# A change to a kernel

A Trainium2 kernel in raw Bass for eight cores. Each change is traced through the code before it is run; then its result is given, and at the end why.

## The inputs

From the reference program:

~~~python
kernel_name = 'mk_recurrent_d1_jaxref_2048_e0c6b1'
~~~

The reference program's inputs, by name, type and shape, before any split over the cores:

~~~text
L0_attn_feat_patch: float32 [8, 2048, 2048]
L0_attn_ln_w: float32 [2048]
L0_attn_ln_b: float32 [2048]
L0_attn_in_proj_W: float32 [96, 2048]
L0_attn_conv_w: float32 [96, 1, 3]
L0_attn_conv_b: float32 [96]
L0_attn_x_proj_W: float32 [38, 96]
L0_attn_dt_proj_W: float32 [96, 6]
L0_attn_dt_proj_b: float32 [96]
L0_attn_A_log: float32 [96, 16]
L0_attn_D_param: float32 [96]
L0_attn_out_proj_W: float32 [2048, 96]
L0_ffn_w1: float32 [5632, 2048]
L0_ffn_w2: float32 [2048, 5632]
L0_ffn_w3: float32 [5632, 2048]
~~~

## The kernel

This version passes the check below. Parts that the changes do not touch are left out, as marked.

~~~python
import numpy as np
from contextlib import ExitStack
import concourse.bass as bass
import concourse.mybir as mybir
from concourse.bass_utils import run_bass_kernel_spmd
F32 = mybir.dt.float32
BF16 = mybir.dt.bfloat16
I16 = mybir.dt.int16
F8 = mybir.dt.float8e4
AF = mybir.ActivationFunctionType
ALU = mybir.AluOpType
AXX = mybir.AxisListType.X
L = 2048
C = 2048
H = 5632
D = 96
NST = 16
RK = 6
EPS = 1e-5
NT = L // 128
NCC = C // 128
HB = 512
NHB = H // HB
NK2 = H // 128
EARLY = 5
WN = float(H * C)
NSTG = 4
# ... lines 28 to 33 stand in the diff
U3 = len(UNITS)
for _hb in range(EARLY, NHB):
    for _t in range(NT):
        UNITS += [("a", _hb, _t), ("b", _hb, _t)]
NU = len(UNITS)
UI = {u: i for i, u in enumerate(UNITS)}
# ... lines 40 to 60 stand in the diff
    _put(D1, ("d", "1", 0, _q))
_m3 = [("m", "3", b, q) for b in range(1, NHB) for q in range(4)]
_m3 += [("d", "3", 0, q) for q in range(4)]
_q1 = [("q", "1", hb, q) for hb in range(1, EARLY) for q in range(4)]
_free = [u for u in range(75) if not (u % 16 in (2, 5, 8, 11) and u < 64)]
_pick = {_free[(i * (len(_free) - 1)) // 43] for i in range(44)}
for _u in range(75):
    if _u % 16 in (2, 5, 8, 11) and _u < 64:
        _put(AFTER[_u], _q1.pop(0))
    elif _u in _pick:
        _put(AFTER[_u], _m3.pop(0))
U_SUM3 = 75
U_FIN3 = 77
U_QD3 = 77
# ... lines 75 to 86 stand in the diff
for _hb in range(EARLY, NHB):
    _q = [("q", m, _hb + 1, q) for m in "13" for q in range(4)] if _hb + 1 < NHB else []
    for _t in range(NT):
        _w = AFTER[UI[("b", _hb, _t)]]
        if _q and _t in (0, 1, 3, 4, 6, 7, 9, 10):
            _put(_w, _q.pop(0))
        if _hb < EARLY + 3:
            _n = 1 if _m2 and _t < 15 else 0
            for _ in range(_n):
                _put(_w, _m2.pop(0))
        elif _hb < NHB - 1:
            _n = 1 if _t >= 1 and len(_q2) > (30 if _hb == NHB - 3 else 15) else 0
            for _ in range(_n):
                _put(_w, _q2.pop(0))
        elif 1 <= _t <= 8:
            for _ in range(2):
                if _q2:
# ... lines 104 to 116 stand in the diff
MPASS["1"] = _n
for _p in D1:
    _n += 1
    PASS_DONE[_p] = _n
    QORD[_p] = len(QORD)
for _u in range(NU):
    for _p in AFTER[_u]:
# ... lines 124 to 131 left out
    if _u == U_QD3:
        for _p in D3:
            _n += 1
            PASS_DONE[_p] = _n
            QORD[_p] = len(QORD)
# ... lines 137 to 145 stand in the diff
SPILL_P = {QPIECE[("2", k, 0)]: k for k in SPILL}
SPILL_SLOT = {s: [p for p in SPILL_P if p % NSTG == s] for s in range(NSTG)}
def qx_home(k):
# ... lines 149 to 156 stand in the diff
EXP_AT = {}
for _s in range(2 * NST):
    _u = U_SC0 + SCD * _s - 2
    if _u >= U3 - 2 and (_s - (U3 - U_SC0) // SCD) % 2 == 1:
        _u -= SCD
    EXP_AT.setdefault(_u, []).append(_s)
def build_core_program():
    nc = bass.Bass("TRN2", target_bir_lowering=False)
    dr = {}
    def din(name, shp, dt=F32, kind="ExternalInput"):
        dr[name] = nc.dram_tensor(name, list(shp), dt, kind=kind).ap()
    din("x", (L, C))
# ... lines 169 to 175 stand in the diff
    din("Alog", (D, NST))
    din("Dp", (D, 1))
    din("convw", (D, 3))
    din("convb", (D, 1))
    din("dtb", (D, 1))
    din("lnw", (128, NCC))
    din("lnb", (128, NCC))
    din("out", (L, C), kind="ExternalOutput")
    din("h_scr", (L, H), kind="Internal")
# ... lines 185 to 189 left out
    SB = lambda n, shp, dt=F32: es.enter_context(nc.sbuf_tensor(n, list(shp), dt))
    SEM = lambda n: es.enter_context(nc.semaphore(n))
    qx = SB("qx", (128, NT * C), BF16)
    wq = SB("wq", (128, 4 * 8192), F8)
    stg = SB("stg", (128, NSTG * 2048))
    i16 = SB("i16", (128, 2 * 2048), I16)
    sh = SB("sh", (128, 6 * HB))
    yb = SB("yb", (D, L))
    at = SB("at", (128, 46 * 256))
    ident = SB("ident", (128, 128))
# ... lines 200 to 215 stand in the diff
    r12c = SB("r12c", (128, NT))
    axc = SB("axc", (128, NT))
    tc1 = SB("tc1", (128, NT))
    szc = SB("szc", (128, NT))
    sxi = SB("sxi", (128, NT))
    sx1 = SB("sx1", (128, NT))
    sx3 = SB("sx3", (128, NT))
    hsq = SB("hsq", (128, NT))
    hsd = SB("hsd", (128, NT))
    hst = SB("hst", (128, 2 * NT))
    th = SB("th", (128, 16))
    convw_c = lambda j: sm[0:D, j:j + 1]
    convb_c = sm[0:D, 3:4]
    dtb_c = sm[0:D, 4:5]
    Dp_c = sm[0:D, 5:6]
    bvec_c = sm[0:D, 6:7]
    one_c = sm[0:D, 7:8]
    eps_c = sm[:, 8:9]
    eps2_c = sm[:, 9:10]
    carry_c = sm[0:D, 10:11]
# ... lines 236 to 240 left out
    def mcol(p):
        kind, m, b, q = PIECES[p]
        i = WS[m] * NK2 + (b if m == "2" else 4 * b + q)
# ... lines 244 to 250 stand in the diff
    qbb = lambda t: sh[:, (t % 3) * 1024:(t % 3 + 1) * 1024].bitcast(BF16)
    dump = i16[:, 0:2048].bitcast(BF16)
    stg_s = lambda p: stg[:, (p % NSTG) * 2048:(p % NSTG + 1) * 2048]
# ... lines 254 to 262 stand in the diff
    dA = lambda s: at[0:D, 16 * KB + (s % 3) * HL:16 * KB + (s % 3 + 1) * HL]
# ... lines 264 to 271 stand in the diff
    HT = [at2[:, 0:NK2 * 128], wq2[:, 8192:8192 + NK2 * 128]]
    outproj_sb = at[0:D, 11 * KB:19 * KB]
    qx8 = qx[:].bitcast(F8)
    def w2c(k):
        if k < N_AT:
            return at8[:, 19 * 1024 + k * 2048:19 * 1024 + (k + 1) * 2048]
        if k < N_AT + N_WQ:
            i = k - N_AT
# ... lines 280 to 282 left out
    xo = lambda t: wqf[:, (t % 2) * 2048:(t % 2 + 1) * 2048]
    gg = lambda v: sh[:, (v % 3) * HB:(v % 3 + 1) * HB]
    rr = lambda v: sh[:, (3 + v % 3) * HB:(4 + v % 3) * HB]
# ... lines 286 to 297 stand in the diff
    s_zt = SEM("s_zt")
    s_zev = SEM("s_zev")
    s_qt = SEM("s_qt")
    s_qev = SEM("s_qev")
    s_ip = SEM("s_ip")
    s_ipe = SEM("s_ipe")
# ... lines 304 to 318 stand in the diff
    s_pje = SEM("s_pje")
    s_bcs = SEM("s_bcs")
    s_sp = SEM("s_sp")
    s_du = SEM("s_du")
# ... lines 323 to 339 left out
    NCST = 10
    def bank_wait(eng, i):
# ... lines 342 to 346 left out
        elif UNITS[k][0] == "a":
            eng.wait_ge(s_ea, AORD[UNITS[k]] + 1)
        else:
            eng.wait_ge(s_eb, BORD[UNITS[k]] + 1)
    blk_ctx = nc.Block("main")
# ... lines 352 to 365 stand in the diff
            elif o < NP:
                sy.wait_ge(s_pc, PASS_DONE[o])
            else:
                sy.wait_ge(s_pc, PASS_END + (o - NP) + 1)
        def load_piece(p):
            kind, m, b, q = PIECES[p]
            if p >= NSTG:
                slot_wait(p - NSTG)
            src = dr["w2T"][b] if m == "2" else wsrc[m][b, q]
            sy.dma_start(out=stg_s(p), in_=src).then_inc(s_stg[p % NSTG], 16)
        def load_h(t, j):
            n = 4 * t + j
# ... lines 378 to 385 stand in the diff
        def turn_h(t, j):
            n = 4 * t + j
            sy.wait_ge(s_q2, NQ + n + 1)
            if t >= 2 and j == 0:
                sy.wait_ge(s_mf, 4 * (t - 2) + 4)
            sy.dma_start_transpose(
# ... lines 392 to 394 left out
            ).then_inc(s_ht[n % 2], 16)
        def load_x(t):
            if t >= 2:
# ... lines 398 to 406 stand in the diff
            for p in AFTER[u]:
                load_piece(p)
            kind, hb, t = UNITS[u]
            if u == U3 + 64:
                sy.wait_ge(s_ya, 2 * NST)
                sy.dma_start(out=outproj_sb, in_=dr["outprojT"][:]).then_inc(s_op, 16)
            if kind == "b" and hb == NHB - 1 and t >= 8:
# ... lines 414 to 421 left out
        sy.wait_ge(s_mm, NU)
# ... lines 423 to 431 left out
                    if t + 2 < NT:
                        load_h(t + 2, j)
        for i in range(2):
# ... lines 435 to 443 stand in the diff
        g.drain()
        g.tensor_single_scalar(ident[:], iob, 0.0, ALU.is_equal)
# ... lines 446 to 454 stand in the diff
            g.wait_ge(s_zt, 4 * (t - 4) + 4)
# ... lines 456 to 468 stand in the diff
                g.wait_ge(s_bcs, 16)
                g.wait_ge(s_du, 1)
            if s >= 2:
                g.wait_ge(s_yp, s - 1)
                g.wait_ge(s_ya, s - 1)
            g.dma_start(out=Bn(s), in_=dr["bc_scr"][n:n + 1, half(s)]
                        .to_broadcast([D, HL])).then_inc(s_bl[s % 2], 16)
            g.dma_start(out=Cn(s), in_=dr["bc_scr"][NST + n:NST + n + 1, half(s)]
                        .to_broadcast([D, HL])).then_inc(s_cl[s % 2], 16)
        def add_y(s):
            g.wait_ge(s_yp, s + 1)
            g.tensor_tensor(yb[:, half(s)], yb[:, half(s)], Cn(s), ALU.add
# ... lines 481 to 505 stand in the diff
                g.tensor_tensor(Bn(s), Bn(s), du[:, half(s)], ALU.mult
                                ).then_inc(s_bm, 1)
                if s >= 1:
                    add_y(s - 1)
                if s + 1 < 2 * NST:
                    load_bc(s + 1)
            if u == U_SC0 + SCD * 2 * NST:
                add_y(2 * NST - 1)
            if u >= 1:
                for p in AFTER[u - 1]:
                    if p in SPILL_P:
                        g.wait_ge(s_q2, QORD[p] + 1)
                        g.dma_start(out=dr["w2q_scr"][SPILL_P[p]], in_=stg8(p)
                                    ).then_inc(s_w2s[p % NSTG], 16)
            if kind == "b" and hb == NHB - 1 and t == 0:
                for i in range(NSTG):
                    g.wait_ge(s_w2s[i], 16 * len(SPILL_SLOT[i]))
# ... lines 523 to 528 stand in the diff
                                    ).then_inc(s_w2l, 16)
        for v in range(4 * NT):
            t, cb = v // 4, v % 4
            g.wait_ge(s_ev, v + 1)
            g.dma_start(out=dr["out"][t * 128:(t + 1) * 128, cb * 512:(cb + 1) * 512],
# ... lines 534 to 544 stand in the diff
                    pe.wait_ge(s_fold, 1)
                if g >= 2:
                    pe.wait_ge(s_ipe, g - 1)
            pe.wait_ge(s_zev, 16 * g + 12 + b + 1)
            for c in range(4 * b, 4 * b + 4):
                ins = pe.matmul(ps[6 + g % 2][0:D, :], inproj_sb[:, c * D:(c + 1) * D],
                                zT[:, c, :], start=(c == 0), stop=(c == NCC - 1))
            ins.then_inc(s_ip, 1)
        def turn_q(t):
            pe.wait_ge(s_qb, t + 1)
            for b in range(2):
# ... lines 556 to 558 left out
                for c in range(8):
                    ins = pe.transpose(bk[:, c * 128:(c + 1) * 128],
                                       qbb(t)[:, (8 * b + c) * 128:(8 * b + c + 1) * 128],
                                       identb[:])
                ins.then_inc(s_qt, 1)
        pe.wait_ge(s_gset, 1)
        for t in range(NT):
            pe.wait_ge(s_zn, t + 1)
            for b in range(4):
                if t % 4 == 0 and t > 0:
                    in_proj(t // 4 - 1, b)
                if t >= 1:
                    pe.wait_ge(s_zev, 4 * (t - 1) + b + 1)
                for c in range(4):
                    cc = 4 * b + c
                    ins = pe.transpose(ps[b][:, c * 128:(c + 1) * 128],
                                       xt(t)[:, cc * 128:(cc + 1) * 128], ident[:])
# ... lines 576 to 581 stand in the diff
        def mean_total(i, m):
            pe.wait_ge(s_msum, i)
            pe.matmul(ps[6][:, 0:1], onesm[:], wcol(m), start=True, stop=True
# ... lines 585 to 588 left out
        pe.wait_ge(s_zev, 4 * NT)
        for u in range(NU):
            kind, hb, t = UNITS[u]
            m = "1" if kind == "a" else "3"
            bank_wait(pe, u)
            for c in range(NCC):
                if t == 0 and c % 4 == 0:
                    pe.wait_ge(s_q2, QORD[QPIECE[(m, hb, c // 4)]] + 1)
                ins = pe.matmul(bank(u)[:], qx[:, t * C + c * 128:t * C + (c + 1) * 128],
                                wq_s((m, hb))[:, c * HB:(c + 1) * HB],
                                start=(c == 0), stop=(c == NCC - 1))
            ins.then_inc(s_mm, 1)
            if U_PJ <= u < U_PJ + 4:
                j = u - U_PJ
                cols = slice(j * 512, (j + 1) * 512)
                if j == 0:
# ... lines 605 to 626 stand in the diff
        for v in range(4 * NT):
            t, cb = v // 4, v % 4
            cols = slice(cb * 512, (cb + 1) * 512)
# ... lines 630 to 633 left out
            pe.matmul(ps[6 + v % 2][:], yb[:, t * 128:(t + 1) * 128], outproj_sb[:, cols],
# ... lines 635 to 639 left out
            if v == 0:
                pe.wait_ge(s_q2, NQ)
                pe.wait_ge(s_w2l, 16 * N_SP)
            for k in range(NK2):
                ins = pe.matmul(bank(NU + v)[:], HT[t % 2][:, k * 128:(k + 1) * 128],
                                w2c(k)[:, cols], start=(k == 0), stop=(k == NK2 - 1))
# ... lines 646 to 666 stand in the diff
            v.drain()
            v.tensor_scalar(axc[:, c1], axc[:, c1], tc1[:, c1], EPS, ALU.mult, ALU.max)
            v.drain()
            v.reciprocal(szc[:, c1], axc[:, c1])
            v.tensor_single_scalar(sxi[:, c1], axc[:, c1], 1.0 / 127.0, ALU.mult)
            v.drain()
            v.tensor_scalar(szc[:, c1], szc[:, c1], tc1[:, c1], 127.0, ALU.mult, ALU.mult)
            v.drain()
            if t >= 3:
                v.wait_ge(s_qt, 2 * (t - 3) + 2)
# ... lines 677 to 708 stand in the diff
            if m == "2":
                v.tensor_single_scalar(w2h_c, winv(m), 1.0 / 127.0, ALU.mult)
            else:
                v.tensor_single_scalar((sx1 if m == "1" else sx3)[:], sxi[:], winv(m),
                                       ALU.mult)
            v.reciprocal(wscale(m), winv(m))
            v.drain()
            v.tensor_copy(th[:, 10:11], wscale(m)).then_inc(s_thr, 1)
        def dual_sum(p):
            v.wait_ge(s_stg[p % NSTG], 16 * (p // NSTG + 1))
            v.tensor_reduce(mcol(p), stg_s(p), AXX, ALU.add, apply_absolute_value=True)
        def clip_piece(p):
            kind, m, b, q = PIECES[p]
            n = QORD[p]
            v.wait_ge(s_pc, PASS_DONE[p])
            if m == "2":
                dst = stg8(p) if p in SPILL_P else w2c(b)
                if b == 0:
                    v.wait_ge(s_ya, 2 * NST)
                if b in QX_DIR:
                    v.wait_ge(s_mm, UI[("b", NHB - 1, qx_home(b)[0])] + 1)
            else:
                dst = wq_s((m, b))[:, q * 2048:(q + 1) * 2048]
                i = WIDX[(m, b)]
# ... lines 733 to 739 stand in the diff
            c1 = slice(t, t + 1)
            mx = hst[:, t:t + 1]
            v.drain()
            v.tensor_reduce(mx, hmx[:, t * NHB:(t + 1) * NHB], AXX, ALU.max)
            v.drain()
            v.tensor_scalar(mx, mx, sx3[:, c1], EPS, ALU.mult, ALU.max)
            v.drain()
            v.reciprocal(hst[:, NT + t:NT + t + 1], mx)
            v.tensor_single_scalar(hsd[:, c1], mx, w2h_c, ALU.mult)
            v.drain()
            v.tensor_scalar(hsq[:, c1], hst[:, NT + t:NT + t + 1], sx3[:, c1], 127.0,
                            ALU.mult, ALU.mult).then_inc(s_hc, 1)
        def h_cast(n):
# ... lines 753 to 778 stand in the diff
                        h_cast(t - 10)
            if u >= 1:
                for p in AFTER[u - 1]:
                    if PIECES[p][0] == "q":
                        clip_piece(p)
                    elif PIECES[p][0] == "d":
                        dual_sum(p)
            if u == U_QD3 + 1:
# ... lines 787 to 811 stand in the diff
                v.tensor_single_scalar(spt[:, j * 512:(j + 1) * 512], ps[6 + j % 2][0:D, :],
                                       dtb_c, ALU.add).then_inc(s_pje, 1)
            if u == U_DU:
# ... lines 815 to 823 stand in the diff
                v.wait_ge(s_ex, s + 1)
                v.drain()
                v.tensor_tensor_scan(Bn(s), dA(s), Bn(s), 0.0 if s % 2 == 0 else carry_c,
                                     ALU.mult, ALU.add).then_inc(s_sc, 1)
                v.drain()
                if s % 2 == 0:
                    v.tensor_copy(carry_c, Bn(s)[:, HL - 1:HL])
                v.wait_ge(s_cl[s % 2], 16 * (s // 2 + 1))
                v.tensor_tensor(Cn(s), Bn(s), Cn(s), ALU.mult).then_inc(s_yp, 1)
        for n in (6, 7):
            h_cast(n)
        for w in range(4 * NT):
            t, cb = w // 4, w % 4
            c1 = slice(t, t + 1)
            cols = slice(cb * 512, (cb + 1) * 512)
# ... lines 839 to 847 stand in the diff
            v.drain()
            v.wait_ge(s_g, w + 1)
            v.tensor_tensor(rr(w), rr(w), gg(w), ALU.mult)
            v.drain()
            v.tensor_tensor(xo(t)[:, cols], rr(w), xo(t)[:, cols], ALU.add).then_inc(s_ev, 1)
            if 1 <= t < NT - 1 and cb in (0, 1):
                for j in (2 * cb, 2 * cb + 1):
                    h_cast(4 * (t + 1) + j)
    @blk.scalar
# ... lines 857 to 874 stand in the diff
                sc.activation(qx[:, t * C + b * 1024:t * C + (b + 1) * 1024],
                              ps[4 + b][:].bitcast(BF16), AF.Copy).then_inc(s_qev, 1)
        def sum_piece(p):
            sc.wait_ge(s_stg[p % NSTG], 16 * (p // NSTG + 1))
            sc.activation(stg_s(p), stg_s(p), AF.Abs, accum_out=mcol(p)).then_inc(s_pc, 1)
        def scale_piece(p):
            n = QORD[p]
            sc.wait_ge(s_stg[p % NSTG], 16 * (p // NSTG + 1))
# ... lines 883 to 886 left out
        def h_piece(n):
            t = n // 4
            p = NP + n
            sc.wait_ge(s_stg[p % NSTG], 16 * (p // NSTG + 1))
# ... lines 891 to 893 left out
                sc.wait_ge(s_ht[n % 2], 16 * ((n - 2) // 2 + 1))
            else:
# ... lines 896 to 909 stand in the diff
        for p in D1:
            scale_piece(p)
        for u in range(NU):
            kind, hb, t = UNITS[u]
            if u == U2B:
                sc.preload_act_table_set("exp_and_others")
            if u == U3:
                sc.preload_act_table_set("silu_and_others")
# ... lines 918 to 929 stand in the diff
                for s in EXP_AT[u]:
                    if s == 0:
                        sc.wait_ge(s_du, 1)
                    if s >= 3:
                        sc.wait_ge(s_sc, s - 2)
                    sc.activation(dA(s), delta[:, half(s)], AF.Exp,
                                  scale=A_sb[:, s // 2:s // 2 + 1]).then_inc(s_ex, 1)
                if u >= U3:
                    sc.preload_act_table_set("silu_and_others")
            for p in AFTER[u]:
                if PIECES[p][0] == "m":
                    sum_piece(p)
                elif PIECES[p][0] == "q":
# ... lines 943 to 958 stand in the diff
                sc.activation(spt, spt, AF.Abs)
                sc.activation(A_sb[:], A_sb[:], AF.Copy, scale=-1.0)
                sc.drain()
                sc.activation(spt, spt, AF.Exp, scale=-1.0)
                sc.drain()
                sc.activation(spt, spt, AF.Ln, bias=one_c).then_inc(s_sp, 1)
                sc.preload_act_table_set("silu_and_others")
            if kind == "b" and hb == NHB - 1 and t >= 9:
                h_piece(t - 9)
        h_piece(7)
        for w in range(4 * NT):
            t, cb = w // 4, w % 4
            sc.wait_ge(s_mf, w + 1)
            if w == 0:
                sc.wait_ge(s_eb, NT * NHB)
            if w >= 3:
                sc.wait_ge(s_ev, w - 2)
            sc.activation(gg(w), bank(NU + w)[:], AF.Silu, scale=hsd[:, t:t + 1]
                          ).then_inc(s_g, 1)
            if 1 <= t < NT - 1 and cb in (0, 1):
# ... lines 979 to 988 left out
def kernel(L0_attn_feat_patch, L0_attn_ln_w, L0_attn_ln_b, L0_attn_in_proj_W,
# ... lines 990 to 992 left out
    f32 = lambda a: np.ascontiguousarray(np.asarray(a), dtype=np.float32)
    x = f32(L0_attn_feat_patch)
    def blocks(w):
        w = f32(w).reshape(NHB, HB, 4, 4, 128).transpose(0, 2, 4, 3, 1)
        return np.ascontiguousarray(w).reshape(NHB, 4, 128, 4 * HB)
    shared = {
# ... lines 999 to 1007 stand in the diff
        "convw": f32(L0_attn_conv_w).reshape(D, 3),
        "convb": f32(L0_attn_conv_b).reshape(D, 1),
        "dtb": f32(L0_attn_dt_proj_b).reshape(D, 1),
        "lnw": np.ascontiguousarray(f32(L0_attn_ln_w).reshape(NCC, 128).T),
        "lnb": np.ascontiguousarray(f32(L0_attn_ln_b).reshape(NCC, 128).T),
# ... lines 1013 to 1022 left out
~~~

## The check

Each version is built for the chip and then run in the instruction-level simulator with its race detector on. The run must end, and the outputs must be finite and agree with the reference within bounds. A version can fail by a data race, a semaphore race, a deadlock, NaN or inf, wrong values, a read of memory that it has not written, or a refusal by the build. The simulator fills memory that was never written with NaN and refuses most reads of bytes that still belong to an earlier tile.

## Change 1, to the kernel above

~~~diff
--- before.py
+++ after.py
@@ -28,6 +28,7 @@
 HP = H // 4
 HL = L // 2
 NB = 6
+NG = 7
 UNITS = [("a", hb, t) for hb in range(EARLY) for t in range(NT)]
 U2B = len(UNITS)
 UNITS += [("b", hb, t) for hb in range(EARLY) for t in range(NT)]
@@ -40,21 +41,27 @@
 AORD = {u: i for i, u in enumerate([x for x in UNITS if x[0] == "a"])}
 BORD = {u: i for i, u in enumerate([x for x in UNITS if x[0] == "b"])}
 NEARLY = EARLY * NT
+def gslot_a(j):
+    return j if j < NEARLY else NEARLY + j
+def gslot_b(k):
+    return NEARLY + k
+def nload(g):
+    return len(range(NEARLY + (g - NEARLY) % NG, g + 1, NG))
 WBLK = [("1", hb) for hb in range(EARLY)] + [("3", hb) for hb in range(EARLY)]
 for _hb in range(EARLY, NHB):
     WBLK += [("1", _hb), ("3", _hb)]
 WIDX = {b: i for i, b in enumerate(WBLK)}
 def end_unit(b):
     return UI[("a" if b[0] == "1" else "b", b[1], NT - 1)]
-PRO = [[] for _ in range(NT)]
+PRO = [[] for _ in range(NT + 1)]
 AFTER = [[] for _ in range(NU)]
 PIECES = []
 def _put(where, piece):
     PIECES.append(piece)
     where.append(len(PIECES) - 1)
 _m1 = [("m", "1", b, q) for b in range(1, NHB) for q in range(4)]
-for _t in range(NT):
-    for _ in range(((_t + 1) * 40) // NT - (_t * 40) // NT):
+for _t in range(NT + 1):
+    for _ in range(((_t + 1) * 36) // NT - (_t * 36) // NT if _t < NT else 4):
         _put(PRO[_t], _m1.pop(0))
 D1 = []
 for _q in range(4):
@@ -75,12 +82,8 @@
 D3 = [p for p in range(len(PIECES)) if PIECES[p][:2] == ("d", "3")]
 _q3 = [("q", "3", hb, q) for hb in range(1, EARLY) for q in range(4)]
 _q3 += [("q", m, EARLY, q) for m in "13" for q in range(4)]
-for _u in range(U2B, U3):
-    _t, _hb = _u % 16, (_u - U2B) // 16
-    if _hb < EARLY - 1 and _t in (1, 5, 9, 12):
-        _put(AFTER[_u], _q3.pop(0))
-    elif _hb == EARLY - 1 and _t in (1, 3, 5, 7, 9, 11, 13, 14):
-        _put(AFTER[_u], _q3.pop(0))
+for _i in range(24):
+    _put(AFTER[U2B + 1 + 3 * _i], _q3.pop(0))
 assert not _q1 and not _q3 and not _m3
 _m2 = [("m", "2", k, 0) for k in range(NK2)]
 _q2 = [("q", "2", k, 0) for k in range(NK2)]
@@ -104,13 +107,14 @@
                     _put(_w, _q2.pop(0))
     assert not _q
 assert not _m2 and not _q2
-U_FIN2 = UI[("b", EARLY + 2, NT - 1)]
+U_SUM2 = UI[("b", EARLY + 2, NT - 1)]
+U_TOT2 = U_SUM2 + 8
 NP = len(PIECES)
 PASS_DONE = {}
 QORD = {}
 MPASS = {}
 _n = 0
-for _t in range(NT):
+for _t in range(NT + 1):
     for _p in PRO[_t]:
         _n += 1
         PASS_DONE[_p] = _n
@@ -137,9 +141,9 @@
 PASS_END = _n
 NQ = len(QORD)
 QPIECE = {PIECES[p][1:]: p for p in QORD}
-N_AT = 13
+N_AT = 12
 N_WQ = 2
-N_SP = 16
+N_SP = 17
 QX_DIR = list(range(N_AT + N_SP, NK2))
 QX_SPL = list(range(N_AT + N_WQ, N_AT + N_SP))
 SPILL = list(range(N_AT, N_AT + N_SP))
@@ -149,8 +153,8 @@
     if k in QX_DIR:
         i = k - QX_DIR[0]
         return i // 2, i % 2
-    i = k - QX_SPL[0]
-    return 8 + i // 2, i % 2
+    i = len(QX_DIR) + k - QX_SPL[0]
+    return i // 2, i % 2
 U_CV, U_SU, U_PJ, U_DT, U_SPL, U_DU, U_BC0 = 8, 12, 16, 22, 28, 30, 34
 U_SC0, SCD = 84, 4
 SCAN_AT = {U_SC0 + SCD * s: s for s in range(2 * NST)}
@@ -169,7 +173,7 @@
     din("w1B", (NHB, 4, 128, 4 * HB))
     din("w3B", (NHB, 4, 128, 4 * HB))
     din("w2T", (NK2, 128, C))
-    din("inprojT", (C, D))
+    din("inprojT", (128, NCC * D))
     din("outprojT", (D, C))
     din("xprojT", (D, RK + 2 * NST))
     din("dtT", (RK, D))
@@ -200,16 +204,15 @@
     identb = SB("identb", (128, 128), BF16)
     onesm = SB("onesm", (128, 128))
     xprojT_sb = SB("xprojT_sb", (D, RK + 2 * NST))
-    dtT_sb = SB("dtT_sb", (RK, D))
+    dtT_sb = SB("dtT_sb", (2 * NST + RK, D))
     A_sb = SB("A_sb", (D, NST))
     sm = SB("sm", (128, 16))
     lnw_sb = SB("lnw_sb", (128, NCC))
     lnb_sb = SB("lnb_sb", (128, NCC))
     mtmp = SB("mtmp", (128, 3 * NK2))
     hmx = SB("hmx", (128, NT * NHB))
-    nmc = SB("nmc", (128, NT))
-    ssum = SB("ssum", (128, NT))
-    ssq = SB("ssq", (128, NT))
+    mv = SB("mv", (128, 2 * NT))
+    bst = SB("bst", (128, 2 * 24))
     std1 = SB("std1", (128, NT))
     std12 = SB("std12", (128, NT))
     r1c = SB("r1c", (128, NT))
@@ -244,7 +247,7 @@
         return mtmp[:, i:i + 1]
     xt = lambda t: at[:, (t % 4) * 2048:(t % 4 + 1) * 2048]
     inproj_sb = at[:, 8192:8192 + NCC * D]
-    xin = at[0:D, 38 * 256:46 * 256]
+    xin = yb
     wqf = wq[:].bitcast(F32)
     zT = wqf.rearrange("p (a b) -> p a b", b=512)
     qb = lambda t: sh[:, (t % 3) * 1024:(t % 3 + 1) * 1024].bitcast(I16)
@@ -254,9 +257,9 @@
     stg8 = lambda p: stg_s(p)[:, 0:512].bitcast(F8)
     i16_s = lambda n: i16[:, (n % 2) * 2048:(n % 2 + 1) * 2048]
     wq_s = lambda b: wq[:, (WIDX[b] % 4) * 8192:(WIDX[b] % 4 + 1) * 8192]
-    ga = lambda j: sh[:, (j % 3) * HB:(j % 3 + 1) * HB]
-    hs = lambda k: sh[:, (3 + k % 3) * HB:(4 + k % 3) * HB]
     KB = 256
+    gs = lambda g: (sh[:, (g % NG) * HB:(g % NG + 1) * HB] if g % NG < 6
+                    else at[:, 44 * KB:46 * KB])
     delta = at[0:D, 0:8 * KB]
     du = at[0:D, 8 * KB:16 * KB]
     spt = at[0:D, 16 * KB:24 * KB]
@@ -264,8 +267,8 @@
     Bn = lambda s: at[0:D, 28 * KB + (s % 2) * HL:28 * KB + (s % 2 + 1) * HL]
     Cn = lambda s: at[0:D, 36 * KB + (s % 2) * HL:36 * KB + (s % 2 + 1) * HL]
     half = lambda s: slice((s % 2) * HL, (s % 2 + 1) * HL)
-    bc_sb = at[0:2 * NST, 24 * KB:32 * KB]
-    dr_sb = at[0:RK, 32 * KB:40 * KB]
+    bcd_sb = at[0:2 * NST + RK, 8 * KB:16 * KB]
+    ucv = at[0:D, 32 * KB:40 * KB]
     at8 = at[:].bitcast(F8)
     at2 = at[:].bitcast(BF16)
     wq2 = wq[:].bitcast(BF16)
@@ -286,12 +289,14 @@
     ps = [es.enter_context(nc.psum_tensor(f"ps{i}", [128, 512], F32)) for i in range(8)]
     bank = lambda i: ps[i % NB]
     s_cst = SEM("s_cst")
+    s_xf = [SEM(f"s_xf{i}") for i in range(4)]
     s_x = [SEM(f"s_x{i}") for i in range(4)]
     s_stg = [SEM(f"s_stg{i}") for i in range(NSTG)]
     s_gset = SEM("s_gset")
     s_bv = SEM("s_bv")
     s_fold = SEM("s_fold")
     s_st = SEM("s_st")
+    s_sq = SEM("s_sq")
     s_zn = SEM("s_zn")
     s_qi = SEM("s_qi")
     s_qb = SEM("s_qb")
@@ -304,15 +309,16 @@
     s_pc = SEM("s_pc")
     s_msum = SEM("s_msum")
     s_mtot = SEM("s_mtot")
+    s_ds = SEM("s_ds")
     s_thr = SEM("s_thr")
     s_q2 = SEM("s_q2")
     s_w2s = [SEM(f"s_w2s{i}") for i in range(NSTG)]
     s_mm = SEM("s_mm")
     s_ea = SEM("s_ea")
     s_eb = SEM("s_eb")
-    s_as = [SEM(f"s_as{i}") for i in range(3)]
-    s_al = [SEM(f"s_al{i}") for i in range(3)]
-    s_hs = [SEM(f"s_hs{i}") for i in range(3)]
+    s_hm = SEM("s_hm")
+    s_gs = [SEM(f"s_gs{i}") for i in range(NG)]
+    s_al = [SEM(f"s_al{i}") for i in range(NG)]
     s_cv = SEM("s_cv")
     s_u = SEM("s_u")
     s_pj = SEM("s_pj")
@@ -352,14 +358,11 @@
     blk = blk_ctx.__enter__()
     @blk.sync
     def _(sy):
-        for src, dst in (("Alog", A_sb[:]), ("Dp", Dp_c), ("convw", sm[0:D, 0:3]),
-                         ("convb", convb_c), ("dtb", dtb_c), ("lnw", lnw_sb[:]),
-                         ("lnb", lnb_sb[:]), ("xprojT", xprojT_sb[:]),
-                         ("dtT", dtT_sb[:])):
-            sy.dma_start(out=dst, in_=dr[src][:]).then_inc(s_cst, 16)
-        sy.dma_start(out=inproj_sb.rearrange("p (a d) -> p a d", a=NCC),
-                     in_=dr["inprojT"].rearrange("(a p) d -> p a d", p=128)
-                     ).then_inc(s_cst, 16)
+        def first_x(t):
+            sy.dma_start(out=xt(t), in_=dr["x"][t * 128:(t + 1) * 128, :]
+                         ).then_inc(s_xf[t], 16)
+        first_x(0)
+        first_x(1)
         def slot_wait(o):
             if o in SPILL_P:
                 sy.wait_ge(s_w2s[o % NSTG], 16 * (SPILL_SLOT[o % NSTG].index(o) + 1))
@@ -378,8 +381,8 @@
             p = NP + n
             slot_wait(p - NSTG)
             if j == 0:
-                k = BORD[("b", NHB - 1, t)]
-                sy.wait_ge(s_hs[k % 3], 16 * (k // 3 + 1))
+                g = gslot_b(BORD[("b", NHB - 1, t)])
+                sy.wait_ge(s_gs[g % NG], 16 * (g // NG + 1))
             sy.dma_start(out=stg_s(p)[:, 0:HP],
                          in_=dr["h_scr"][t * 128:(t + 1) * 128, j * HP:(j + 1) * HP]
                          ).then_inc(s_stg[p % NSTG], 16)
@@ -398,9 +401,19 @@
                 sy.wait_ge(s_o[t % 2], 64 * (t // 2))
             sy.dma_start(out=xo(t), in_=dr["x"][t * 128:(t + 1) * 128, :]
                          ).then_inc(s_xo[t % 2], 16)
-        for t in range(NT):
+        for t in range(NT + 1):
             for p in PRO[t]:
                 load_piece(p)
+            if t < 2:
+                first_x(2 + t)
+            if t == 0:
+                sy.dma_start(out=inproj_sb, in_=dr["inprojT"][:]).then_inc(s_cst, 16)
+                for src, dst in (("lnw", lnw_sb[:]), ("lnb", lnb_sb[:]),
+                                 ("Alog", A_sb[:]), ("Dp", Dp_c),
+                                 ("convw", sm[0:D, 0:3]), ("convb", convb_c),
+                                 ("dtb", dtb_c), ("xprojT", xprojT_sb[:]),
+                                 ("dtT", dtT_sb[2 * NST:2 * NST + RK, :])):
+                    sy.dma_start(out=dst, in_=dr[src][:]).then_inc(s_cst, 16)
         for p in D1:
             load_piece(p)
         for u in range(NU):
@@ -435,9 +448,9 @@
             sy.wait_ge(s_o[i], 64 * (NT // 2))
     @blk.gpsimd
     def _(g):
-        for t in range(4):
-            g.dma_start(out=xt(t), in_=dr["x"][t * 128:(t + 1) * 128, :]
-                        ).then_inc(s_x[t % 4], 16)
+        g.memset(sm[:, 8:9], EPS)
+        g.memset(sm[:, 9:10], EPS * EPS)
+        g.memset(sm[0:D, 7:8], 1.0)
         iob = sh[:, 0:128]
         g.iota(iob, [[1, 128]], channel_multiplier=-1,
                allow_small_or_imprecise_dtypes=True)
@@ -446,9 +459,6 @@
         g.drain()
         g.tensor_copy(identb[:], ident[:])
         g.memset(onesm[:], 1.0)
-        g.memset(sm[:, 8:9], EPS)
-        g.memset(sm[:, 9:10], EPS * EPS)
-        g.memset(sm[0:D, 7:8], 1.0)
         g.drain()
         g.tensor_copy(th[:, 15:16], sm[:, 8:9]).then_inc(s_gset, 1)
         for t in range(4, NT):
@@ -456,13 +466,6 @@
             g.wait_ge(s_qi, t - 4 + 1)
             g.dma_start(out=xt(t), in_=dr["x"][t * 128:(t + 1) * 128, :]
                         ).then_inc(s_x[t % 4], 16)
-        def load_gate(k):
-            if k < 3:
-                g.wait_ge(s_as[k], 16 * len(range(k, NEARLY, 3)))
-            else:
-                g.wait_ge(s_eb, k - 2)
-            g.dma_start(out=ga(k), in_=dr["a_scr"][k // NT, k % NT]
-                        ).then_inc(s_al[k % 3], 16)
         def load_bc(s):
             n = s // 2
             if s == 0:
@@ -481,25 +484,12 @@
                             ).then_inc(s_ya, 1)
         for u in range(NU):
             kind, hb, t = UNITS[u]
-            if kind == "a" and u < U2B:
-                g.wait_ge(s_ea, u + 1)
-                g.dma_start(out=dr["a_scr"][hb, t], in_=ga(u)
-                            ).then_inc(s_as[u % 3], 16)
             if u == U_DT:
-                g.wait_ge(s_pje, 8)
-                g.dma_start(out=dr["bc_scr"][:], in_=bc_sb).then_inc(s_bcs, 16)
+                g.wait_ge(s_pje, 4)
+                g.dma_start(out=dr["bc_scr"][:], in_=bcd_sb[0:2 * NST, :]
+                            ).then_inc(s_bcs, 16)
             if u == U_BC0:
                 load_bc(0)
-            if u == U2B - 1:
-                for k in range(3):
-                    load_gate(k)
-            if kind == "b":
-                k = BORD[UNITS[u]]
-                g.wait_ge(s_eb, k + 1)
-                g.dma_start(out=dr["h_scr"][t * 128:(t + 1) * 128, hb * HB:(hb + 1) * HB],
-                            in_=hs(k)).then_inc(s_hs[k % 3], 16)
-                if k + 3 < NEARLY:
-                    load_gate(k + 3)
             if u in SCAN_AT:
                 s = SCAN_AT[u]
                 g.wait_ge(s_bl[s % 2], 16 * (s // 2 + 1))
@@ -523,6 +513,7 @@
                 for k in range(N_AT, N_AT + N_WQ):
                     g.dma_start(out=w2c(k), in_=dr["w2q_scr"][k]).then_inc(s_w2l, 16)
             if kind == "b" and hb == NHB - 1:
+                g.wait_ge(s_mm, u + 1)
                 for k in QX_SPL:
                     if qx_home(k)[0] == t:
                         g.dma_start(out=w2c(k), in_=dr["w2q_scr"][k]
@@ -534,11 +525,6 @@
                         in_=xo(t)[:, cb * 512:(cb + 1) * 512]).then_inc(s_o[t % 2], 16)
     @blk.tensor
     def _(pe):
-        pe.wait_ge(s_cst, 16 * NCST)
-        for c in range(NCC):
-            ins = pe.matmul(ps[6][0:D, 0:1], inproj_sb[:, c * D:(c + 1) * D],
-                            lnb_sb[:, c:c + 1], start=(c == 0), stop=(c == NCC - 1))
-        ins.then_inc(s_bv, 1)
         def in_proj(g, b):
             if b == 0:
                 if g == 0:
@@ -576,6 +562,13 @@
                 ins.then_inc(s_zt, 1)
             if t >= 1:
                 turn_q(t - 1)
+            if t == 1:
+                pe.wait_ge(s_cst, 16 * NCST)
+                for c in range(NCC):
+                    ins = pe.matmul(ps[6][0:D, 0:1], inproj_sb[:, c * D:(c + 1) * D],
+                                    lnb_sb[:, c:c + 1], start=(c == 0),
+                                    stop=(c == NCC - 1))
+                ins.then_inc(s_bv, 1)
         turn_q(NT - 1)
         for b in range(4):
             in_proj(NT // 4 - 1, b)
@@ -605,22 +598,20 @@
                     pe.wait_ge(s_u, 1)
                     pe.wait_ge(s_thr, 1)
                     pe.wait_ge(s_ipe, 4)
-                else:
-                    pe.wait_ge(s_pje, 2 * j)
-                pe.matmul(ps[6][0:2 * NST, :], xprojT_sb[:, RK:RK + 2 * NST],
-                          yb[:, cols], start=True, stop=True)
-                pe.matmul(ps[7][0:RK, :], xprojT_sb[:, 0:RK], yb[:, cols],
+                if j >= 2:
+                    pe.wait_ge(s_pje, j - 1)
+                pe.matmul(ps[6 + j % 2][0:2 * NST + RK, :], xprojT_sb[:], ucv[:, cols],
                           start=True, stop=True).then_inc(s_pj, 1)
             if U_DT <= u < U_DT + 4:
                 j = u - U_DT
-                pe.wait_ge(s_pje, 8 + max(0, j - 1))
-                pe.matmul(ps[6 + j % 2][0:D, :], dtT_sb[:],
-                          dr_sb[:, j * 512:(j + 1) * 512],
+                pe.wait_ge(s_pje, 4 + max(0, j - 1))
+                pe.matmul(ps[6 + j % 2][0:D, :], dtT_sb[2 * NST:2 * NST + RK, :],
+                          bcd_sb[2 * NST:2 * NST + RK, j * 512:(j + 1) * 512],
                           start=True, stop=True).then_inc(s_pj, 1)
             if u == U_FIN3:
-                pe.wait_ge(s_pje, 12)
+                pe.wait_ge(s_pje, 8)
                 mean_total(2, "3")
-            if u == U_FIN2:
+            if u == U_TOT2:
                 mean_total(3, "2")
         pe.wait_ge(s_op, 16)
         pe.wait_ge(s_ya, 2 * NST)
@@ -646,21 +637,24 @@
             ins.then_inc(s_mf, 1)
     @blk.vector
     def _(v):
-        v.wait_ge(s_cst, 16 * NCST)
-        v.wait_ge(s_gset, 1)
-        v.wait_ge(s_bv, 1)
-        v.tensor_copy(bvec_c, ps[6][0:D, 0:1])
-        ip3 = inproj_sb.rearrange("p (a d) -> p a d", a=NCC)
-        v.tensor_tensor(ip3, ip3, lnw_sb[:].unsqueeze(2).to_broadcast([128, NCC, D]),
-                        ALU.mult).then_inc(s_fold, 1)
+        def x_stats(t):
+            b6 = bst[:, (t % 2) * 24:(t % 2 + 1) * 24]
+            if t < 4:
+                v.wait_ge(s_xf[t], 16)
+            else:
+                v.wait_ge(s_x[t % 4], 16 * (t // 4))
+            for i in range(4):
+                v.bn_stats(b6[:, 6 * i:6 * i + 6], xt(t)[:, i * 512:(i + 1) * 512])
+            v.drain()
+            v.bn_aggr(mv[:, 2 * t:2 * t + 2], b6).then_inc(s_st, 1)
         def x_head(t):
             c1 = slice(t, t + 1)
-            v.wait_ge(s_st, t + 1)
+            v.wait_ge(s_sq, t + 1)
             v.reciprocal(r1c[:, c1], std1[:, c1])
             v.reciprocal(r12c[:, c1], std12[:, c1])
             v.drain()
-            v.tensor_scalar(xt(t), xt(t), nmc[:, c1], r12c[:, c1], ALU.add, ALU.mult
-                            ).then_inc(s_zn, 1)
+            v.tensor_scalar(xt(t), xt(t), mv[:, 2 * t:2 * t + 1], r12c[:, c1],
+                            ALU.subtract, ALU.mult).then_inc(s_zn, 1)
             v.tensor_tensor(tc1[:, c1], std12[:, c1], r1c[:, c1], ALU.mult)
             v.drain()
             v.tensor_reduce(axc[:, c1], xt(t), AXX, ALU.max, apply_absolute_value=True)
@@ -677,32 +671,33 @@
             v.tensor_single_scalar(qb(t), xt(t), szc[:, c1], ALU.mult).then_inc(s_qi, 1)
             v.drain()
             v.tensor_copy(qbb(t), qb(t)).then_inc(s_qb, 1)
-        def z_out(t):
-            g, o = t // 4, (t % 4) * 128
-            for b in range(4):
-                v.wait_ge(s_zt, 4 * t + b + 1)
-                if t % 4 == 0 and g >= 1:
-                    v.wait_ge(s_ip, 4 * (g - 1) + b + 1)
-                v.tensor_copy(zT[:, 4 * b:4 * b + 4, o:o + 128],
-                              ps[b][:].rearrange("p (a b) -> p a b", b=128)
-                              ).then_inc(s_zev, 1)
         def ip_out(g):
             v.wait_ge(s_ip, 4 * g + 4)
             v.tensor_single_scalar(xin[:, g * 512:(g + 1) * 512], ps[6 + g % 2][0:D, :],
                                    bvec_c, ALU.add).then_inc(s_ipe, 1)
+        v.wait_ge(s_gset, 1)
+        x_stats(0)
         for t in range(NT):
+            if t + 1 < NT:
+                x_stats(t + 1)
             x_head(t)
-            if t >= 1:
-                z_out(t - 1)
+            if t == 2:
+                v.wait_ge(s_bv, 1)
+                v.tensor_copy(bvec_c, ps[6][0:D, 0:1])
+                ip3 = inproj_sb.rearrange("p (a d) -> p a d", a=NCC)
+                v.tensor_tensor(ip3, ip3,
+                                lnw_sb[:].unsqueeze(2).to_broadcast([128, NCC, D]),
+                                ALU.mult).then_inc(s_fold, 1)
             if t % 4 == 2 and t > 4:
                 ip_out(t // 4 - 1)
-        z_out(NT - 1)
-        ip_out(NT // 4 - 1)
-        def mean_sum(i, m):
+        def mean_sum(m):
             v.drain()
             v.wait_ge(s_pc, MPASS[m])
+            if m == "1":
+                v.wait_ge(s_ds, 2)
             v.tensor_reduce(wcol(m), mtmp[:, WS[m] * NK2:(WS[m] + 1) * NK2], AXX, ALU.add
                             ).then_inc(s_msum, 1)
+        def mean_scale(i, m):
             v.wait_ge(s_mtot, i)
             v.tensor_scalar(winv(m), ps[6][:, 0:1], 1.0 / WN, EPS, ALU.mult, ALU.max)
             v.drain()
@@ -733,7 +728,7 @@
                 if i >= 4:
                     v.wait_ge(s_mm, end_unit(WBLK[i - 4]) + 1)
                 else:
-                    v.wait_ge(s_ip, NT)
+                    v.wait_ge(s_ip, 12 + WIDX[(m, b)] + 1)
             v.tensor_scalar(dst, i16_s(n), -1.0, 1.0, ALU.max, ALU.min, saturate=False
                             ).then_inc(s_q2, 1)
         def h_scale(t):
@@ -753,26 +748,27 @@
             v.wait_ge(s_pc, PASS_END + n + 1)
             pc = i16_s(NQ + n)[:, 0:HP]
             v.tensor_copy(pc.bitcast(BF16), pc).then_inc(s_q2, 1)
-        for p in D1:
+        for p in D1[:2]:
             dual_sum(p)
-        mean_sum(1, "1")
+        mean_sum("1")
+        mean_scale(1, "1")
         for p in D1:
             clip_piece(p)
+        ip_out(NT // 4 - 1)
         for u in range(NU):
             kind, hb, t = UNITS[u]
             if kind == "b":
                 k = BORD[UNITS[u]]
                 v.wait_ge(s_mm, u + 1)
+                g = gslot_b(k)
                 if k < NEARLY:
-                    v.wait_ge(s_al[k % 3], 16 * (k // 3 + 1))
+                    v.wait_ge(s_al[g % NG], 16 * nload(g))
                 else:
                     v.wait_ge(s_ea, k + 1)
-                if k >= 3:
-                    v.wait_ge(s_hs[k % 3], 16 * ((k - 3) // 3 + 1))
-                v.tensor_tensor(hs(k), bank(u)[:], ga(k), ALU.mult).then_inc(s_eb, 1)
+                v.tensor_tensor(gs(g), bank(u)[:], gs(g), ALU.mult).then_inc(s_eb, 1)
                 v.drain()
-                v.tensor_reduce(hmx[:, t * NHB + hb:t * NHB + hb + 1], hs(k), AXX, ALU.max,
-                                apply_absolute_value=True)
+                v.tensor_reduce(hmx[:, t * NHB + hb:t * NHB + hb + 1], gs(g), AXX, ALU.max,
+                                apply_absolute_value=True).then_inc(s_hm, 1)
                 if hb == NHB - 1:
                     h_scale(t)
                     if t >= 10:
@@ -787,25 +783,28 @@
                 for p in D3:
                     clip_piece(p)
             if u == U_SUM3:
-                mean_sum(2, "3")
-            if u == U_FIN2:
-                mean_sum(3, "2")
+                mean_sum("3")
+                mean_scale(2, "3")
+            if u == U_SUM2:
+                mean_sum("2")
+            if u == U_TOT2 + 1:
+                mean_scale(3, "2")
             if u == U_CV:
                 v.drain()
-                v.tensor_scalar(yb[:], xin, convw_c(1), convb_c, ALU.mult, ALU.add)
+                v.tensor_scalar(ucv, xin[:], convw_c(1), convb_c, ALU.mult, ALU.add)
                 v.drain()
-                v.scalar_tensor_tensor(yb[:, 1:L], xin[:, 0:L - 1], convw_c(0), yb[:, 1:L],
-                                       ALU.mult, ALU.add)
+                v.scalar_tensor_tensor(ucv[:, 1:L], xin[:, 0:L - 1], convw_c(0),
+                                       ucv[:, 1:L], ALU.mult, ALU.add)
                 v.drain()
-                v.scalar_tensor_tensor(yb[:, 0:L - 1], xin[:, 1:L], convw_c(2),
-                                       yb[:, 0:L - 1], ALU.mult, ALU.add
+                v.scalar_tensor_tensor(ucv[:, 0:L - 1], xin[:, 1:L], convw_c(2),
+                                       ucv[:, 0:L - 1], ALU.mult, ALU.add
                                        ).then_inc(s_cv, 1)
             if U_PJ <= u < U_PJ + 4:
                 j = u - U_PJ
                 cols = slice(j * 512, (j + 1) * 512)
                 v.wait_ge(s_pj, j + 1)
-                v.tensor_copy(bc_sb[:, cols], ps[6][0:2 * NST, :]).then_inc(s_pje, 1)
-                v.tensor_copy(dr_sb[:, cols], ps[7][0:RK, :]).then_inc(s_pje, 1)
+                v.tensor_copy(bcd_sb[:, cols], ps[6 + j % 2][0:2 * NST + RK, :]
+                              ).then_inc(s_pje, 1)
             if U_DT <= u < U_DT + 4:
                 j = u - U_DT
                 v.wait_ge(s_pj, 4 + j + 1)
@@ -815,9 +814,11 @@
                 v.wait_ge(s_sp, 1)
                 v.scalar_tensor_tensor(delta, spt, 0.001, delta, ALU.mult, ALU.add)
                 v.drain()
-                v.tensor_tensor(du, delta, yb[:], ALU.mult)
+                v.wait_ge(s_bcs, 16)
+                v.tensor_tensor(du, delta, ucv, ALU.mult)
+                v.tensor_single_scalar(yb[:], ucv, Dp_c, ALU.mult)
                 v.drain()
-                v.tensor_single_scalar(yb[:], yb[:], Dp_c, ALU.mult).then_inc(s_du, 1)
+                v.tensor_copy(carry_c, Dp_c).then_inc(s_du, 1)
             if u - 1 in SCAN_AT:
                 s = SCAN_AT[u - 1]
                 v.wait_ge(s_bm, s + 1)
@@ -839,9 +840,10 @@
             if cb == 0:
                 v.wait_ge(s_xo[t % 2], 16 * (t // 2 + 1))
             if w == 0:
-                for i in range(3):
-                    v.wait_ge(s_hs[i], 16 * len(range(i, NT * NHB, 3)))
-            v.tensor_scalar(rr(w), xo(t)[:, cols], nmc[:, c1], r1c[:, c1], ALU.add, ALU.mult)
+                for i in range(NG):
+                    v.wait_ge(s_gs[i], 16 * len(range(i, NEARLY + NT * NHB, NG)))
+            v.tensor_scalar(rr(w), xo(t)[:, cols], mv[:, 2 * t:2 * t + 1], r1c[:, c1],
+                            ALU.subtract, ALU.mult)
             v.wait_ge(s_po, w + 1)
             v.drain()
             v.tensor_tensor(rr(w), ps[6 + w % 2][:], rr(w), ALU.add)
@@ -857,18 +859,22 @@
     def _(sc):
         sc.preload_act_table_set("sqrt_and_others")
         sc.wait_ge(s_gset, 1)
-        def x_stats(t):
+        def x_roots(t):
             c1 = slice(t, t + 1)
-            sc.wait_ge(s_x[t % 4], 16 * (t // 4 + 1))
-            sc.activation(dump, xt(t), AF.Copy, accum_out=ssum[:, c1])
-            sc.drain()
-            sc.activation(nmc[:, c1], ssum[:, c1], AF.Copy, scale=-1.0 / C)
-            sc.drain()
-            sc.activation(dump, xt(t), AF.Square, bias=nmc[:, c1], accum_out=ssq[:, c1])
-            sc.drain()
-            sc.activation(std1[:, c1], ssq[:, c1], AF.Sqrt, scale=1.0 / C, bias=eps_c)
-            sc.activation(std12[:, c1], ssq[:, c1], AF.Sqrt, scale=(1.0 + EPS) / C,
-                          bias=eps2_c).then_inc(s_st, 1)
+            va = mv[:, 2 * t + 1:2 * t + 2]
+            sc.wait_ge(s_st, t + 1)
+            sc.activation(std1[:, c1], va, AF.Sqrt, bias=eps_c)
+            sc.activation(std12[:, c1], va, AF.Sqrt, scale=1.0 + EPS, bias=eps2_c
+                          ).then_inc(s_sq, 1)
+        def z_out(t):
+            g, o = t // 4, (t % 4) * 128
+            for b in range(4):
+                sc.wait_ge(s_zt, 4 * t + b + 1)
+                if t % 4 == 0 and g >= 1:
+                    sc.wait_ge(s_ip, 4 * (g - 1) + b + 1)
+                sc.activation(zT[:, 4 * b:4 * b + 4, o:o + 128],
+                              ps[b][:].rearrange("p (a b) -> p a b", b=128), AF.Copy
+                              ).then_inc(s_zev, 1)
         def q_out(t):
             for b in range(2):
                 sc.wait_ge(s_qt, 2 * t + b + 1)
@@ -896,14 +902,24 @@
                 sc.wait_ge(s_q2, NQ - 1 + n)
             sc.activation(i16_s(NQ + n)[:, 0:HP], stg_s(p)[:, 0:HP], AF.Copy,
                           scale=hsq[:, t:t + 1]).then_inc(s_pc, 1)
+        x_roots(0)
         for t in range(NT):
-            x_stats(t)
+            if t + 1 < NT:
+                x_roots(t + 1)
+            if t >= 1:
+                z_out(t - 1)
             for p in PRO[t]:
                 sum_piece(p)
-            if t >= 2:
-                q_out(t - 2)
-        q_out(NT - 2)
+            if t >= 1:
+                q_out(t - 1)
+        z_out(NT - 1)
+        for p in PRO[NT]:
+            sum_piece(p)
         q_out(NT - 1)
+        for p in D1[2:]:
+            sc.wait_ge(s_stg[p % NSTG], 16 * (p // NSTG + 1))
+            sc.drain()
+            sc.activation(dump, stg_s(p), AF.Abs, accum_out=mcol(p)).then_inc(s_ds, 1)
         sc.preload_act_table_set("silu_and_others")
         sc.wait_ge(s_thr, 1)
         sc.drain()
@@ -918,12 +934,23 @@
             if kind == "a":
                 j = AORD[UNITS[u]]
                 sc.wait_ge(s_mm, u + 1)
-                if j >= NEARLY:
-                    sc.wait_ge(s_eb, j - 2)
-                elif j >= 3:
-                    sc.wait_ge(s_as[j % 3], 16 * (j // 3))
-                sc.activation(ga(j), bank(u)[:], AF.Silu, scale=sx1[:, t:t + 1]
+                g = gslot_a(j)
+                if g >= NG:
+                    sc.wait_ge(s_gs[g % NG], 16 * (g // NG))
+                sc.activation(gs(g), bank(u)[:], AF.Silu, scale=sx1[:, t:t + 1]
                               ).then_inc(s_ea, 1)
+            if U2B - 4 <= u < U3 - 4:
+                k = u - (U2B - 4)
+                g = gslot_b(k)
+                sc.wait_ge(s_gs[g % NG], 16 * (g // NG))
+                sc.dma_start(out=gs(g), in_=dr["a_scr"][k // NT, k % NT]
+                             ).then_inc(s_al[g % NG], 16)
+            if kind == "b":
+                k = BORD[UNITS[u]]
+                g = gslot_b(k)
+                sc.wait_ge(s_hm, k + 1)
+                sc.dma_start(out=dr["h_scr"][t * 128:(t + 1) * 128, hb * HB:(hb + 1) * HB],
+                             in_=gs(g)).then_inc(s_gs[g % NG], 16)
             if u in EXP_AT:
                 if u >= U3:
                     sc.preload_act_table_set("exp_and_others")
@@ -943,16 +970,20 @@
                     if PIECES[p][1] == "2":
                         sc.wait_ge(s_thr, 3)
                     scale_piece(p)
+            if u < U2B:
+                sc.wait_ge(s_ea, u + 1)
+                sc.dma_start(out=dr["a_scr"][hb, t], in_=gs(u)
+                             ).then_inc(s_gs[u % NG], 16)
             if u == U_QD3:
                 sc.wait_ge(s_thr, 2)
                 for p in D3:
                     scale_piece(p)
             if u == U_SU:
                 sc.wait_ge(s_cv, 1)
-                sc.activation(yb[:], yb[:], AF.Silu).then_inc(s_u, 1)
+                sc.activation(ucv, ucv, AF.Silu).then_inc(s_u, 1)
             if u == U_SPL:
                 sc.preload_act_table_set("natural_log_exp_and_others")
-                sc.wait_ge(s_pje, 12)
+                sc.wait_ge(s_pje, 8)
                 sc.activation(A_sb[:], A_sb[:], AF.Exp)
                 sc.activation(delta, spt, AF.Relu, scale=0.001)
                 sc.drain()
@@ -999,9 +1030,10 @@
         "w1B": blocks(L0_ffn_w1),
         "w3B": blocks(L0_ffn_w3),
         "w2T": np.ascontiguousarray(f32(L0_ffn_w2).T).reshape(NK2, 128, C),
-        "inprojT": np.ascontiguousarray(f32(L0_attn_in_proj_W).T),
+        "inprojT": np.ascontiguousarray(f32(L0_attn_in_proj_W).reshape(D, NCC, 128)
+                                        .transpose(2, 1, 0)).reshape(128, NCC * D),
         "outprojT": np.ascontiguousarray(f32(L0_attn_out_proj_W).T),
-        "xprojT": np.ascontiguousarray(f32(L0_attn_x_proj_W).T),
+        "xprojT": np.ascontiguousarray(np.roll(f32(L0_attn_x_proj_W), -RK, axis=0).T),
         "dtT": np.ascontiguousarray(f32(L0_attn_dt_proj_W).T),
         "Alog": f32(L0_attn_A_log),
         "Dp": f32(L0_attn_D_param).reshape(D, 1),
~~~

### Trace

1. The diff, in order:
- Adds NG=7, `gslot_a`, `gslot_b`, `nload`. PRO gets 17 lists (36 + 4 pieces). The q3 pieces move to units 81, 84, ...
- `U_FIN2` splits into `U_SUM2` and `U_TOT2 = U_SUM2 + 8`.
- N_AT is 12, N_SP is 17, and `qx_home` is renumbered.
- New layouts: inprojT, xprojT rolled, dtT at partitions 32..37; xin = yb; ucv, bcd_sb and gs(6) in `at`.
- Semaphores s_xf, s_sq, s_ds, s_hm, s_gs[7] are new; s_al goes from 3 to 7.
- Sync issues first_x and the constants. Gate and h DMAs move from gpsimd to scalar.
- PE: the bias matmul moves to t==1, x_proj becomes one matmul, and the pje counts shrink.
- Vector: bn_stats, mean_sum/mean_scale split, conv into ucv. Scalar: roots, z_out, two of the D1 sums.

2. First loads. `x_stats` waits `s_xf[t] >= 16` for t<4, else `s_x[t%4] >= 16*(t//4)`. Pool now increments s_x only for t>=4: t=4 gives 16, t=15 gives 48 = 16*3. Constants: one plus nine DMAs is 10 = NCST. Vector no longer waits s_cst; lnw is read after `s_bv`, which PE raises after s_cst. Ordered.

3. Could the prologue loop lock? Vector at t=3 runs x_stats(4), which needs s_zt 4 and s_qi 1, both from tile 0. x_head(3) needs s_qt 2, from turn_q(0) at PE t=1, which needs s_qb 1. Scalar at t=1 runs x_roots(2) (stats at vector t=1), then z_out(0) (s_zt 4, PE t=0). z_out(4) needs s_ip 1..4, from in_proj(0) at PE t=4, which needs s_zev 13..16, from z_out(3) at scalar t=4. No cycle.

4. bn statistics: four chunks of 512 give 24 columns, a drain, then aggregate to mean and variance. `Sqrt(va + eps)` equals the former ssq/C form, and subtracting the mean replaces adding nmc. s_sq orders the cross-engine read.

5. zT against the first clips: slot i<4 waits `s_ip >= 12 + i + 1`. Slot i is 8192 bytes per partition, which is zT rows c=4i..4i+3, exactly what in_proj(3,i) reads. It holds.

6. `at` map in KiB: ucv 32..40 overlaps inproj_sb (32..38), but vector has waited s_ip 16 in ip_out(3) before U_CV. bcd_sb and du share 8..16: du follows s_bcs 16 and s_pj 8. Bn/Cn reach 44 and gs(6) is 44..46. w2c in `at` ends at 19+24=43. load_bc(0) overwrites ucv at 36..40 after s_du, whose increment follows a drain behind both ucv reads.

7. x_proj: M=38 into ps[6+j%2], and j=2 waits pje 1, j=3 waits 2. The dt matmul takes both operands at partition 32, K=6, and rolled rows put dt at 32..37. DT j=2 waits pje 5. FIN3 waits 8, the new total. The banks are evacuated before reuse.

8. Ring of seven. Early a: g=j. Early b: g=80+k. A late a/b pair shares g=80+j. Each g yields one s_gs increment, so `16*(g//7)` is the previous-user count. g=0: no wait. g=80 (unit 76): slot 3, 16*11 covers g=3,...,73. g=87 (unit 83): prior user g=80, whose h DMA scalar issues at unit 80. Late j=175: g=255, prior 248 is b k=168. nload(87)=2, the second load of slot 3. Is a_scr[k] written before it is read? Waits for g=j+7 cover every spill up to 72, and the loads for g=80..86 cover 73..79. Closed.

9. q3 placement: ("3",1) at 81..90, needed at 96; ("3",4) at 117..126, needing s_mm past unit 95, needed at 144; ("1",5) at 129..138, needing unit 111; ("3",5) ends at 150, before 161. All fine.

10. D1 sums: scalar does D1[2:] into dump and vector waits `s_ds, 2`. scale_piece reuses the same i16 bytes on the same engine after a drain. Fine. At 75, `mean_scale(2,"3")` waits PE at 77. Bank 77%6 was last unit 71, which scalar empties without vector, and scalar blocks on thr 2 only at 77. Fine.

11. The w2 mean: can a "q","2" piece be reached before its threshold exists? UNITS from 160 on alternate a and b, so ("b",7,15) = 160 + 2*32 + 31 = 255. U_SUM2=255, U_TOT2=263, and vector's `mean_scale(3, "2")` is at `u == U_TOT2 + 1` = 264.

12. Placement lines unchanged by the diff: `elif _hb < NHB - 1: _n = 1 if _t >= 1 and len(_q2) > (30 if _hb == NHB - 3 else 15)`. NHB=11, so hb=8 takes the 30 limit; len(_q2)=44 > 30. At t=1 the piece ("q","2",0,0) goes into AFTER[UI[("b",8,1)]]. That unit is 256 + 3 = 259.

13. Scalar at unit 259: `if PIECES[p][1] == "2": sc.wait_ge(s_thr, 3)` before scale_piece. s_thr gains one per mean_scale: two by then, the third at vector unit 264. Scalar therefore stops at 259 until vector passes 264.

14. Vector at unit 260: `for p in AFTER[u - 1]`, kind "q", calls clip_piece, which does `v.wait_ge(s_pc, PASS_DONE[p])`. That count includes the scalar pass of this very piece, which sits behind the s_thr wait. Could s_pc reach it otherwise? s_pc is raised only by scalar's passes, in order, so no. Could mean_scale come first? It stands four units later in vector's own stream, after this clip. Vector waits for scalar at 260, scalar waits for vector's 264.

15. Was this closed before? The old `U_FIN2` did the whole mean at 255, ahead of 259. The eight-unit delay overshoots the four-unit gap. PE cannot help: mean_total(3) does not raise s_thr.

16. The ring, bank and `at` checks closed. The cycle of steps 12 to 14 follows from static lists and holds on every schedule, so the forecast is a hang around unit 259, with scalar on s_thr and vector on s_pc.

Verdict before the run: it deadlocks (chance of passing: 3 in 100).

### Result

The version deadlocked.

~~~text
DeadlockException: Deadlock detected!
simulate(): machine quiescent with 5 timeline(s) still parked — deadlock:
  Core 0: DVE waits for ACT, ACT waits for DVE.
  Core 0: DVE is stuck at I-12887 (EventSemaphore, just before kernel.py:732): s_pc (Sem127) is 198 and must be >= 199. ACT I-15931 (Activation, kernel.py:891) would add 1, but comes 3 instructions after I-15928, where ACT is stuck; 121 more instructions would add to it.
  Core 0: ACT is stuck at I-15928 (EventSemaphore, just before kernel.py:891): s_thr (Sem131) is 2 and must be >= 3. DVE I-12913 (TensorCopy, kernel.py:711) would add 1, but comes 26 instructions after I-12887, where DVE is stuck.
  Core 0: PE is stuck at I-6744 (EventSemaphore, just before kernel.py:590): s_ea (Sem138) is 130 and must be >= 131. ACT I-15934 (Activation, kernel.py:940) would add 1, but comes 6 instructions after I-15928, where ACT is stuck; 45 more instructions would add to it.
  Core 0: SP is stuck at I-461 (EventSemaphore, just before kernel.py:378): s_pc (Sem127) is 198 and must be >= 199. ACT I-15931 (Activation, kernel.py:891) would add 1, but comes 3 instructions after I-15928, where ACT is stuck; 121 more instructions would add to it.
  Core 0: PL is stuck at I-1193 (EventSemaphore, just before kernel.py:508): s_q2 (Sem132) is 74 and must be >= 93. DVE I-12889 (TensorScalarPtr, kernel.py:732) would add 1, but comes 2 instructions after I-12887, where DVE is stuck; 121 more instructions would add to it.
~~~

## Trying a fix

Steps 11 to 14 found this fault: ACT stands before unit 259's first w2 scaling with s_thr 2 of 3, and DVE stands in that piece's clip with s_pc 198 of 199, 26 instructions ahead of its own `mean_scale(3, "2")`. The repair here is to finish that scale by vector unit 259. A second slip sits in the tail: `gg(0)` and `gg(1)` reuse ring slots whose h stores g=252 and 253 no printed scalar wait covers.

~~~diff
--- before.py
+++ after.py
@@ -109,5 +109,5 @@
 assert not _m2 and not _q2
 U_SUM2 = UI[("b", EARLY + 2, NT - 1)]
-U_TOT2 = U_SUM2 + 8
+U_TOT2 = U_SUM2 + 3
 NP = len(PIECES)
 PASS_DONE = {}
@@ -1003,4 +1003,6 @@
             if w == 0:
                 sc.wait_ge(s_eb, NT * NHB)
+                for i in range(NG):
+                    sc.wait_ge(s_gs[i], 16 * len(range(i, NEARLY + NT * NHB, NG)))
             if w >= 3:
                 sc.wait_ge(s_ev, w - 2)
~~~

PE now totals at 258 and vector scales at 259, before its clip at 260; scalar needs nothing from vector beyond 259 to reach that point, and the sum at 255 still comes first. The tail wait asks for exactly the final totals of stores and spills that scalar has already issued, so it cannot lock. The risk is a later fault in the w2 spill or output phase, which the deadlock hid and which rests partly on left-out lines. Chance of passing: 84 in 100.

The patched version passed the check.

The run confirms the patch; it was not run on a chip. Moving the total to 258 cures the cycle and gives up five of the eight added units of delay. The tail hunk was not tested alone, so the run does not prove that it was needed, and PE lines there are left out. It waits for all seven ring slots before `gg(0)`, which needs only slot 0, and leaves the `s_eb` wait redundant.

## Why change 1 failed

An in-order stream cannot reach an increment that stands behind its own unmet wait; the rule comes from the code and the message. Before the change, vector did the whole mean at 255, ahead of the first w2 scaling. A chip would be expected to hang too (not run), since the Trainium skill's page on debugging hangs lists an unsatisfiable set of semaphore waits as a cause.

The trace in hindsight. The forecast was right. Steps 11 to 14 decided it, and the recount agrees: ("b", 7, 15) is 255, ("b", 8, 1) is 256 + 3 = 259, and the scale is at 264. Step 15's "PE cannot help" also holds.

One step claims too much. Step 16 says "The ring, bank and `at` checks closed", yet step 8 never tested the ring's end. `sc.wait_ge(s_eb, NT * NHB)` covers the multiply of g=252 but not the h_scr DMA that reads its slot, and no printed line orders that read before `gg(0)`. The race is likely but no run showed it: the failing version stopped earlier, and the patched version already had the `s_gs` waits.

The failing run settles the cycle alone. The patched version keeps the code of steps 2 to 10 apart from those waits, so its pass supports those checks.

To carry over. When a statistic's final step is moved to a later unit, find the first unit where any engine waits for it, and check that the producing stream, before that step, meets no wait for an increment that the waiting engine gives only after its own wait. Waits on that engine's earlier increments do no harm.
